# First full version of the embedding-gather, two-layer CIN and three-layer top tower kernel, hand-synchronised across five engines

A Trainium2 kernel in raw Bass, reviewed for correctness before it was run.

## The reference

~~~python
import numpy as np
import jax
import jax.numpy as jnp
def _softmax(x, axis=-1):
    return jax.nn.softmax(x, axis=axis)
def _gelu(x):
    return jax.nn.gelu(x, approximate=True)
def _silu(x):
    return jax.nn.silu(x)
def _sigmoid(x):
    return jax.nn.sigmoid(x)
def _layernorm(x, axis=-1, eps=1e-05):
    m = jnp.mean(x, axis=axis, keepdims=True)
    v = jnp.var(x, axis=axis, keepdims=True)
    return (x - m) / jnp.sqrt(v + eps)
def _scatter_add(tgt, idx, src, axis=0):
    return tgt.at[idx].add(src)
def _segment_sum(src, seg, n):
    return jax.ops.segment_sum(src, seg, n)
kernel_name = 'mk_dlrm_tower_d1_rec_r8_c971e3'
def setup_inputs(seed: int=0):
    np.random.seed(seed)
    _w = jnp.asarray
    def _rec_inputs():
        import jax
        import jax.numpy as jnp
        _tk = jax.random.key(seed)
        dense_ctx = jax.random.normal(jax.random.fold_in(_tk, 190), (512, 16), jnp.float32)
        ids = jnp.stack([jax.random.randint(jax.random.fold_in(_tk, 200 + f), (512,), 0, v, jnp.int32) for f, v in enumerate([12500, 1000, 1000, 12500, 125000, 125000, 125000, 12500, 1250, 12500, 12500, 125000, 125000, 1250, 12500, 125000, 12500, 1250, 1250, 125000, 1250, 1250, 1000, 1250, 1250, 1250, 1250, 1000, 1000, 1000, 1000, 1000])], axis=1)
        tbl_0 = 0.05 * jax.random.normal(jax.random.fold_in(_tk, 500 + 0), (12500, 32), jnp.float32)
        tbl_1 = 0.05 * jax.random.normal(jax.random.fold_in(_tk, 500 + 1), (1000, 32), jnp.float32)
        tbl_2 = 0.05 * jax.random.normal(jax.random.fold_in(_tk, 500 + 2), (1000, 32), jnp.float32)
        tbl_3 = 0.05 * jax.random.normal(jax.random.fold_in(_tk, 500 + 3), (12500, 32), jnp.float32)
        tbl_4 = 0.05 * jax.random.normal(jax.random.fold_in(_tk, 500 + 4), (125000, 32), jnp.float32)
        tbl_5 = 0.05 * jax.random.normal(jax.random.fold_in(_tk, 500 + 5), (125000, 32), jnp.float32)
        tbl_6 = 0.05 * jax.random.normal(jax.random.fold_in(_tk, 500 + 6), (125000, 32), jnp.float32)
        tbl_7 = 0.05 * jax.random.normal(jax.random.fold_in(_tk, 500 + 7), (12500, 32), jnp.float32)
        tbl_8 = 0.05 * jax.random.normal(jax.random.fold_in(_tk, 500 + 8), (1250, 32), jnp.float32)
        tbl_9 = 0.05 * jax.random.normal(jax.random.fold_in(_tk, 500 + 9), (12500, 32), jnp.float32)
        tbl_10 = 0.05 * jax.random.normal(jax.random.fold_in(_tk, 500 + 10), (12500, 32), jnp.float32)
        tbl_11 = 0.05 * jax.random.normal(jax.random.fold_in(_tk, 500 + 11), (125000, 32), jnp.float32)
        tbl_12 = 0.05 * jax.random.normal(jax.random.fold_in(_tk, 500 + 12), (125000, 32), jnp.float32)
        tbl_13 = 0.05 * jax.random.normal(jax.random.fold_in(_tk, 500 + 13), (1250, 32), jnp.float32)
        tbl_14 = 0.05 * jax.random.normal(jax.random.fold_in(_tk, 500 + 14), (12500, 32), jnp.float32)
        tbl_15 = 0.05 * jax.random.normal(jax.random.fold_in(_tk, 500 + 15), (125000, 32), jnp.float32)
        tbl_16 = 0.05 * jax.random.normal(jax.random.fold_in(_tk, 500 + 16), (12500, 32), jnp.float32)
        tbl_17 = 0.05 * jax.random.normal(jax.random.fold_in(_tk, 500 + 17), (1250, 32), jnp.float32)
        tbl_18 = 0.05 * jax.random.normal(jax.random.fold_in(_tk, 500 + 18), (1250, 32), jnp.float32)
        tbl_19 = 0.05 * jax.random.normal(jax.random.fold_in(_tk, 500 + 19), (125000, 32), jnp.float32)
        tbl_20 = 0.05 * jax.random.normal(jax.random.fold_in(_tk, 500 + 20), (1250, 32), jnp.float32)
        tbl_21 = 0.05 * jax.random.normal(jax.random.fold_in(_tk, 500 + 21), (1250, 32), jnp.float32)
        tbl_22 = 0.05 * jax.random.normal(jax.random.fold_in(_tk, 500 + 22), (1000, 32), jnp.float32)
        tbl_23 = 0.05 * jax.random.normal(jax.random.fold_in(_tk, 500 + 23), (1250, 32), jnp.float32)
        tbl_24 = 0.05 * jax.random.normal(jax.random.fold_in(_tk, 500 + 24), (1250, 32), jnp.float32)
        tbl_25 = 0.05 * jax.random.normal(jax.random.fold_in(_tk, 500 + 25), (1250, 32), jnp.float32)
        tbl_26 = 0.05 * jax.random.normal(jax.random.fold_in(_tk, 500 + 26), (1250, 32), jnp.float32)
        tbl_27 = 0.05 * jax.random.normal(jax.random.fold_in(_tk, 500 + 27), (1000, 32), jnp.float32)
        tbl_28 = 0.05 * jax.random.normal(jax.random.fold_in(_tk, 500 + 28), (1000, 32), jnp.float32)
        tbl_29 = 0.05 * jax.random.normal(jax.random.fold_in(_tk, 500 + 29), (1000, 32), jnp.float32)
        tbl_30 = 0.05 * jax.random.normal(jax.random.fold_in(_tk, 500 + 30), (1000, 32), jnp.float32)
        tbl_31 = 0.05 * jax.random.normal(jax.random.fold_in(_tk, 500 + 31), (1000, 32), jnp.float32)
        _rk = jax.random.fold_in(_tk, 7)
        W_top1 = 0.0606339 * jax.random.normal(jax.random.fold_in(_tk, 801), (272, 512), jnp.float32)
        W_top2 = 0.0441942 * jax.random.normal(jax.random.fold_in(_tk, 802), (512, 256), jnp.float32)
        W_top3 = 0.0625 * jax.random.normal(jax.random.fold_in(_tk, 803), (256, 1), jnp.float32)
        b_top1 = jnp.zeros((512,), jnp.float32)
        b_top2 = jnp.zeros((256,), jnp.float32)
        return (dense_ctx, ids, tbl_0, tbl_1, tbl_2, tbl_3, tbl_4, tbl_5, tbl_6, tbl_7, tbl_8, tbl_9, tbl_10, tbl_11, tbl_12, tbl_13, tbl_14, tbl_15, tbl_16, tbl_17, tbl_18, tbl_19, tbl_20, tbl_21, tbl_22, tbl_23, tbl_24, tbl_25, tbl_26, tbl_27, tbl_28, tbl_29, tbl_30, tbl_31, W_top1, b_top1, W_top2, b_top2, W_top3)
    dense_ctx, ids, tbl_0, tbl_1, tbl_2, tbl_3, tbl_4, tbl_5, tbl_6, tbl_7, tbl_8, tbl_9, tbl_10, tbl_11, tbl_12, tbl_13, tbl_14, tbl_15, tbl_16, tbl_17, tbl_18, tbl_19, tbl_20, tbl_21, tbl_22, tbl_23, tbl_24, tbl_25, tbl_26, tbl_27, tbl_28, tbl_29, tbl_30, tbl_31, W_top1, b_top1, W_top2, b_top2, W_top3 = _rec_inputs()
    def _L0_rec_setup():
        import jax, jax.numpy as jnp
        import numpy as np
        B, F, D = (512, 32, 32)
        LAYER_SIZE = [128, 128]
        def _cin_forward(inputs, filters):
            x0 = inputs
            prev = inputs
            outs = []
            for W in filters:
                z = jnp.einsum('bhd,bmd->bhmd', x0, prev)
                b, h, m, d = z.shape
                z = z.reshape(b, h * m, d)
                cur = jnp.einsum('bpd,pn->bnd', z, W[0])
                cur = jax.nn.relu(cur)
                prev = cur
                outs.append(cur)
            result = jnp.concatenate(outs, axis=1)
            return jnp.sum(result, axis=-1)
        key = jax.random.key(seed)
        k1, k2, k3 = jax.random.split(key, 3)
        inputs = jax.random.normal(k1, (B, F, D), dtype=jnp.float32)
        field_nums = [F] + LAYER_SIZE
        filter_0 = jax.random.normal(k2, (1, field_nums[0] * field_nums[0], field_nums[1]), dtype=jnp.float32) * 0.05
        filter_1 = jax.random.normal(k3, (1, field_nums[0] * field_nums[1], field_nums[2]), dtype=jnp.float32) * 0.05
        return {'inputs': inputs, 'filter_0': filter_0, 'filter_1': filter_1}
    _L0_rec_all = _L0_rec_setup()
    _L0_rec_in = {k: v for k, v in _L0_rec_all.items() if k in ('filter_0', 'filter_1')}
    del _L0_rec_all
    return {'dense_ctx': dense_ctx, 'ids': ids, 'tbl_0': tbl_0, 'tbl_1': tbl_1, 'tbl_2': tbl_2, 'tbl_3': tbl_3, 'tbl_4': tbl_4, 'tbl_5': tbl_5, 'tbl_6': tbl_6, 'tbl_7': tbl_7, 'tbl_8': tbl_8, 'tbl_9': tbl_9, 'tbl_10': tbl_10, 'tbl_11': tbl_11, 'tbl_12': tbl_12, 'tbl_13': tbl_13, 'tbl_14': tbl_14, 'tbl_15': tbl_15, 'tbl_16': tbl_16, 'tbl_17': tbl_17, 'tbl_18': tbl_18, 'tbl_19': tbl_19, 'tbl_20': tbl_20, 'tbl_21': tbl_21, 'tbl_22': tbl_22, 'tbl_23': tbl_23, 'tbl_24': tbl_24, 'tbl_25': tbl_25, 'tbl_26': tbl_26, 'tbl_27': tbl_27, 'tbl_28': tbl_28, 'tbl_29': tbl_29, 'tbl_30': tbl_30, 'tbl_31': tbl_31, 'W_top1': W_top1, 'b_top1': b_top1, 'W_top2': W_top2, 'b_top2': b_top2, 'W_top3': W_top3, 'L0_rec_filter_0': _L0_rec_in['filter_0'], 'L0_rec_filter_1': _L0_rec_in['filter_1']}
def reference(dense_ctx, ids, tbl_0, tbl_1, tbl_2, tbl_3, tbl_4, tbl_5, tbl_6, tbl_7, tbl_8, tbl_9, tbl_10, tbl_11, tbl_12, tbl_13, tbl_14, tbl_15, tbl_16, tbl_17, tbl_18, tbl_19, tbl_20, tbl_21, tbl_22, tbl_23, tbl_24, tbl_25, tbl_26, tbl_27, tbl_28, tbl_29, tbl_30, tbl_31, W_top1, b_top1, W_top2, b_top2, W_top3, L0_rec_filter_0, L0_rec_filter_1):
    import jax
    import jax.numpy as jnp
    def _L0_rec_ref(inputs, filter_0, filter_1):
        import jax, jax.numpy as jnp
        import numpy as np
        B, F, D = (512, 32, 32)
        LAYER_SIZE = [128, 128]
        def _cin_forward(inputs, filters):
            x0 = inputs
            prev = inputs
            outs = []
            for W in filters:
                z = jnp.einsum('bhd,bmd->bhmd', x0, prev)
                b, h, m, d = z.shape
                z = z.reshape(b, h * m, d)
                cur = jnp.einsum('bpd,pn->bnd', z, W[0])
                cur = jax.nn.relu(cur)
                prev = cur
                outs.append(cur)
            result = jnp.concatenate(outs, axis=1)
            return jnp.sum(result, axis=-1)
        return _cin_forward(inputs, (filter_0, filter_1))
    e = jnp.stack([tbl_0[ids[:, 0]], tbl_1[ids[:, 1]], tbl_2[ids[:, 2]], tbl_3[ids[:, 3]], tbl_4[ids[:, 4]], tbl_5[ids[:, 5]], tbl_6[ids[:, 6]], tbl_7[ids[:, 7]], tbl_8[ids[:, 8]], tbl_9[ids[:, 9]], tbl_10[ids[:, 10]], tbl_11[ids[:, 11]], tbl_12[ids[:, 12]], tbl_13[ids[:, 13]], tbl_14[ids[:, 14]], tbl_15[ids[:, 15]], tbl_16[ids[:, 16]], tbl_17[ids[:, 17]], tbl_18[ids[:, 18]], tbl_19[ids[:, 19]], tbl_20[ids[:, 20]], tbl_21[ids[:, 21]], tbl_22[ids[:, 22]], tbl_23[ids[:, 23]], tbl_24[ids[:, 24]], tbl_25[ids[:, 25]], tbl_26[ids[:, 26]], tbl_27[ids[:, 27]], tbl_28[ids[:, 28]], tbl_29[ids[:, 29]], tbl_30[ids[:, 30]], tbl_31[ids[:, 31]]], axis=1)
    z = _L0_rec_ref(e, L0_rec_filter_0, L0_rec_filter_1)
    z = z.reshape(z.shape[0], -1)
    h = jnp.concatenate([z, dense_ctx], axis=1)
    h = jnp.maximum(h @ W_top1 + b_top1, 0.0)
    h = jnp.maximum(h @ W_top2 + b_top2, 0.0)
    y = h @ W_top3
    return y
_drawn_inputs = setup_inputs
def setup_inputs(seed=0):
    import zlib
    import numpy as np
    out = dict(_drawn_inputs(seed))
    spreads = {'b_top1': (0.0, 0.445), 'b_top2': (0.0, 0.437)}
    factors = {'tbl_0': 6.132,
     'tbl_1': 6.308,
     'tbl_2': 5.912,
     'tbl_3': 6.229,
     'tbl_4': 6.08,
     'tbl_5': 6.271,
     'tbl_6': 6.047,
     'tbl_7': 6.535,
     'tbl_8': 6.326,
     'tbl_9': 6.358,
     'tbl_10': 5.761,
     'tbl_11': 5.741,
     'tbl_12': 5.93,
     'tbl_13': 6.235,
     'tbl_14': 6.155,
     'tbl_15': 5.934,
     'tbl_16': 6.493,
     'tbl_17': 5.96,
     'tbl_18': 6.221,
     'tbl_19': 6.171,
     'tbl_20': 6.118,
     'tbl_21': 6.441,
     'tbl_22': 6.325,
     'tbl_23': 6.15,
     'tbl_24': 6.643,
     'tbl_25': 5.828,
     'tbl_26': 5.627,
     'tbl_27': 6.107,
     'tbl_28': 6.39,
     'tbl_29': 6.087,
     'tbl_30': 6.054,
     'tbl_31': 5.908,
     'L0_rec_filter_1': 8.0}
    for name, (base, spread) in spreads.items():
        noise = np.random.default_rng([zlib.crc32(name.encode()), seed]).standard_normal(out[name].shape)
        drawn = base * np.exp(spread * noise) if base else spread * noise
        out[name] = jnp.asarray(drawn.astype(out[name].dtype))
    for name, factor in factors.items():
        out[name] = (out[name] * factor).astype(out[name].dtype)
    return out
~~~

## The kernel

A first version; none has passed the check yet.

The kernel gathers 32 embedding fields per row, turns them feature-major on TensorE, and runs both CIN layers over 32 strips of 512 columns. Layer 1 uses the symmetry of the field products, so 17 cyclic shifts with folded weights replace the 1024 pairs. Layer 2 streams products through a four-slot ring into accumulating matmuls. Relu-summed maps collect in `acc`, are pooled over the embedding dimension, and pass through the dense top layers. Explicit semaphores let DMA, DVE, ACT and PE work on neighbouring strips at once.

~~~python
from contextlib import ExitStack
import concourse.bass as bass
from concourse import mybir
F32 = mybir.dt.float32
I32 = mybir.dt.int32
U32 = mybir.dt.uint32
ALU = mybir.AluOpType
ACT = mybir.ActivationFunctionType
AX = mybir.AxisListType
P = 128
FIELDS = 32
DIM = 32
MAPS = 128
GROUPS = 4
PER_GROUP = DIM // GROUPS
HALF = PER_GROUP // 2
COLS = HALF * P
HQ, HI = 8, 4
MQ, MJ = 16, 8
SHIFTS = 16
ST = 4
RING = 4
DMA = 16
def build_cin_tower(nc: bass.Bass, dense_t, ids, tables, w_top1, b_top1, w_top2, b_top2, w_top3,
                    w0_wide, w0_tall, w1, identity, out):
    B = ids.shape[0]
    TILES = B // P
    STRIPS = TILES * 2 * GROUPS
    CTX = dense_t.shape[0]
    N1, N2 = w_top1.shape[1], w_top2.shape[1]
    M1, M2 = N1 // P, N2 // P
    x_rows = nc.dram_tensor("x_rows", [STRIPS, 2 * FIELDS, COLS], F32).ap()
    cur0_rows = nc.dram_tensor("cur0_rows", [2, MAPS, COLS], F32).ap()
    with ExitStack() as ctx:
        def sb(name, shape, dt=F32):
            return ctx.enter_context(nc.sbuf_tensor(name, shape, dt))
        def psum(name, shape):
            return ctx.enter_context(nc.psum_tensor(name, shape, F32))
        def sem(name):
            return ctx.enter_context(nc.semaphore(name))
        ids_sb = sb("ids_sb", [P, TILES, FIELDS], I32)
        emb = sb("emb", [P, TILES, FIELDS, DIM])
        ident = sb("ident", [P, P])
        xt = sb("xt", [P, 2, COLS])
        w0 = sb("w0", [P, ST, MAPS])
        w0_last = sb("w0_last", [SHIFTS, MAPS])
        w1_sb = sb("w1_sb", [P, HI, MJ, MAPS])
        x_shift = sb("x_shift", [P, 2, ST, COLS])
        x_four = sb("x_four", [P, 2, COLS])
        x_far = sb("x_far", [SHIFTS, 2, COLS])
        x_rep = sb("x_rep", [P, 2, HI, COLS])
        cur0 = sb("cur0", [P, 2, COLS])
        cur0_rep = sb("cur0_rep", [P, 2, MJ, COLS])
        z0 = sb("z0", [P, ST, COLS])
        z0_last = sb("z0_last", [SHIFTS, COLS])
        z1 = sb("z1", [P, RING, HI, COLS])
        acc = sb("acc", [P, 2, TILES, COLS])
        pooled = sb("pooled", [P, 2, B])
        ctx_sb = sb("ctx_sb", [CTX, B])
        wt1 = sb("wt1", [P, 2, N1])
        wt1_ctx = sb("wt1_ctx", [CTX, N1])
        wt2 = sb("wt2", [P, M1, N2])
        wt3 = sb("wt3", [P, M2])
        bt1 = sb("bt1", [P, M1])
        bt2 = sb("bt2", [P, M2])
        w0a, w0b = z1[:, 0, :, 0:MAPS], z1[:, 1, :, 0:MAPS]
        w0a_last, w0b_last = z1[0:SHIFTS, 2, 0, 0:MAPS], z1[0:SHIFTS, 2, 1, 0:MAPS]
        h1, h2, y_sb = z1[:, 0, 0:M1, 0:B], z1[:, 1, 0:M2, 0:B], z1[0:1, 2, 0, 0:B]
        ps_x = psum("ps_x", [P, 2, COLS])
        ps0 = psum("ps0", [P, 2, COLS])
        ps1 = psum("ps1", [P, 2, COLS])
        ps_top = psum("ps_top", [P, 2, COLS])
        ids_in = sem("ids_in")
        ident_in = sem("ident_in")
        w0_in = sem("w0_in")
        w1_in = sem("w1_in")
        top_in = sem("top_in")
        gathered = [sem(f"gathered{t}") for t in range(TILES)]
        w0_ready = sem("w0_ready")
        x_turned = sem("x_turned")
        x_copied = sem("x_copied")
        x_stored = [sem(f"x_stored{s}") for s in range(2)]
        shift_in = [sem(f"shift_in{s}") for s in range(2)]
        rep_in = [sem(f"rep_in{s}") for s in range(2)]
        cur0_rep_in = [sem(f"cur0_rep_in{s}") for s in range(2)]
        z0_ready = sem("z0_ready")
        l0_done = sem("l0_done")
        cur0_ready = sem("cur0_ready")
        cur0_stored = sem("cur0_stored")
        z1_ready = sem("z1_ready")
        z1_used = sem("z1_used")
        acc0_done = sem("acc0_done")
        acc1_done = sem("acc1_done")
        acc_zeroed = sem("acc_zeroed")
        pooled_ready = sem("pooled_ready")
        top_sum = sem("top_sum")
        top_act = sem("top_act")
        y_stored = sem("y_stored")
        block = ctx.enter_context(nc.Block())
        @block.gpsimd
        def _(pool):
            pool.wait_ge(ids_in, DMA)
            for t in range(TILES):
                for f in range(FIELDS):
                    nc.gpsimd.indirect_dma_start(
                        out=emb[:, t, f, :], out_offset=None, in_=tables[f],
                        in_offset=bass.IndirectOffsetOnAxis(
                            ap=ids_sb[:, t, f:f + 1].bitcast(U32), axis=0),
                    ).then_inc(gathered[t], DMA)
        @block.sync
        def _(sp):
            def store_x(half_tile, s):
                sp.wait_ge(x_copied, half_tile + 1)
                for twice in range(2):
                    for g in range(GROUPS):
                        sp.dma_start(
                            x_rows[half_tile * GROUPS + g, twice * FIELDS:(twice + 1) * FIELDS, :],
                            xt[g:P:GROUPS, s, :]).then_inc(x_stored[s], DMA)
            def copy_cur0(a, s):
                sp.wait_ge(cur0_ready, a + 1)
                sp.dma_start(cur0_rows[s], cur0[:, s, :]).then_inc(cur0_stored, DMA)
                sp.wait_ge(cur0_stored, (a + 1) * DMA)
                rows = cur0_rows[s].rearrange("(q j) c -> q (j c)", j=MJ)
                sp.dma_start(
                    cur0_rep[:, s].rearrange("p j c -> p (j c)"),
                    rows.unsqueeze(0).to_broadcast([HQ, MQ, MJ * COLS]),
                ).then_inc(cur0_rep_in[s], DMA)
            sp.dma_start(ids_sb[:], ids.rearrange("(t p) f -> p t f", p=P)).then_inc(ids_in, DMA)
            sp.dma_start(ident[:], identity).then_inc(ident_in, DMA)
            for sq in range(SHIFTS // ST):
                for a, src in ((w0a, w0_wide), (w0b, w0_tall)):
                    wide = src is w0_wide
                    step_h = (2 * FIELDS + 1) if wide else (FIELDS + 1)
                    step_s = 1 if wide else FIELDS
                    sp.dma_start(
                        a[sq * FIELDS:(sq + 1) * FIELDS],
                        bass.AP(src.tensor, ST * sq * step_s * MAPS,
                                [[step_h * MAPS, FIELDS], [step_s * MAPS, ST], [1, MAPS]]),
                    ).then_inc(w0_in, DMA)
            for a, src, step_h, step_s in ((w0a_last, w0_wide, 2 * FIELDS + 1, 1),
                                           (w0b_last, w0_tall, FIELDS + 1, FIELDS)):
                sp.dma_start(a, bass.AP(src.tensor, SHIFTS * step_s * MAPS,
                                           [[step_h * MAPS, SHIFTS], [1, MAPS]])).then_inc(w0_in, DMA)
            w1_v = w1.rearrange("o (hq i mq jm) n -> (o hq) mq i (jm n)", hq=HQ, i=HI, mq=MQ)
            for hq in range(HQ):
                sp.dma_start(w1_sb[hq * MQ:(hq + 1) * MQ].rearrange("p i j n -> p i (j n)"),
                             w1_v[hq]).then_inc(w1_in, DMA)
            store_x(0, 0)
            store_x(1, 1)
            copy_cur0(0, 0)
            copy_cur0(1, 1)
            with sp.Fori(0, 2) as k:
                copy_cur0(2 * k + 2, 0)
                copy_cur0(2 * k + 3, 1)
            for half_tile in range(2, 2 * TILES):
                store_x(half_tile, half_tile % 2)
            sp.dma_start(ctx_sb[:], dense_t).then_inc(top_in, DMA)
            sp.dma_start(wt1[:], w_top1[0:2 * P].rearrange("(k p) n -> p k n", p=P)).then_inc(top_in, DMA)
            sp.dma_start(wt1_ctx[:], w_top1[2 * P:2 * P + CTX]).then_inc(top_in, DMA)
            sp.dma_start(wt2[:], w_top2.rearrange("(k p) n -> p k n", p=P)).then_inc(top_in, DMA)
            with nc.allow_non_contiguous_dma(reason="a few hundred bias and column words"):
                sp.dma_start(wt3[:], w_top3.rearrange("(k p) o -> p (k o)", p=P)).then_inc(top_in, DMA)
                sp.dma_start(bt1[:], b_top1.rearrange("(k p) -> p k", p=P)).then_inc(top_in, DMA)
                sp.dma_start(bt2[:], b_top2.rearrange("(k p) -> p k", p=P)).then_inc(top_in, DMA)
            with sp.Fori(3, STRIPS // 2) as k:
                copy_cur0(2 * k, 0)
                copy_cur0(2 * k + 1, 1)
            sp.wait_ge(top_act, M1 + M2 + 1)
            sp.dma_start(out.rearrange("b o -> o b"), y_sb).then_inc(y_stored, DMA)
            sp.wait_ge(y_stored, DMA)
        @block.scalar
        def _(act):
            def wait_stored(s, fillings):
                act.wait_ge(x_stored[s], fillings * 2 * GROUPS * DMA)
            def copy_x(t, s, first):
                act.wait_ge(x_turned, 2 * t + s + 1)
                if not first:
                    wait_stored(s, t)
                nc.scalar.copy(xt[:, s, :], ps_x[:, s, :]).then_inc(x_copied, 1)
            def load_shift(a, s):
                rows = bass.ds(a, 1)
                src = x_rows[rows]
                for sq in range(SHIFTS // ST):
                    lo = x_rows[rows, ST * sq:ST * sq + 1, :].rearrange("o f c -> (o f) c")
                    run = bass.AP(lo.tensor, lo.offset, [[COLS, FIELDS], [1, ST * COLS]])
                    act.dma_start(x_shift[sq * FIELDS:(sq + 1) * FIELDS, s].rearrange("p t c -> p (t c)"),
                                  run).then_inc(shift_in[s], DMA)
                act.dma_start(x_four[:, s, :], src[:, 0:FIELDS, :].to_broadcast(
                    [SHIFTS // ST, FIELDS, COLS])).then_inc(shift_in[s], DMA)
                act.dma_start(x_far[:, s, :], src[:, SHIFTS:FIELDS, :].rearrange(
                    "o f c -> (o f) c")).then_inc(shift_in[s], DMA)
            def load_rep(a, s):
                lo = x_rows[bass.ds(a, 1), 0:1, :].rearrange("o f c -> (o f) c")
                act.dma_start(x_rep[:, s].rearrange("p i c -> p (i c)"),
                              bass.AP(lo.tensor, lo.offset,
                                      [[HI * COLS, HQ], [0, MQ], [1, HI * COLS]])).then_inc(rep_in[s], DMA)
            def step(a, s, next_shift=True, first=False):
                if next_shift:
                    act.wait_ge(z0_ready, a + 1)
                    load_shift(a + 2, s)
                if not first:
                    act.wait_ge(z1_ready, (a - 1) * MJ)
                    act.wait_ge(cur0_stored, (a - 1) * DMA)
                    act.wait_ge(acc0_done, a - 1)
                load_rep(a, s)
                act.wait_ge(l0_done, a + 1)
                nc.scalar.activation(cur0[:, s, :], ps0[:, s, :], ACT.Relu).then_inc(cur0_ready, 1)
            copy_x(0, 0, True)
            copy_x(0, 1, True)
            wait_stored(0, 1)
            wait_stored(1, 1)
            load_shift(0, 0)
            load_shift(1, 1)
            step(0, 0, first=True)
            step(1, 1, first=True)
            with act.Fori(0, 2) as k:
                step(2 * k + 2, 0)
                step(2 * k + 3, 1)
            with act.Fori(1, TILES) as t:
                copy_x(t, 0, False)
                copy_x(t, 1, False)
            wait_stored(0, TILES)
            wait_stored(1, TILES)
            with act.Fori(3, STRIPS // 2 - 1) as k:
                step(2 * k, 0)
                step(2 * k + 1, 1)
            step(STRIPS - 2, 0, next_shift=False)
            step(STRIPS - 1, 1, next_shift=False)
            act.wait_ge(top_in, 7 * DMA)
            for m in range(M1):
                act.wait_ge(top_sum, m + 1)
                nc.scalar.activation(h1[:, m, :], ps_top[:, m % 2, 0:B], ACT.Relu,
                                     bias=bt1[:, m:m + 1]).then_inc(top_act, 1)
            for m in range(M2):
                act.wait_ge(top_sum, M1 + m + 1)
                nc.scalar.activation(h2[:, m, :], ps_top[:, m % 2, 0:B], ACT.Relu,
                                     bias=bt2[:, m:m + 1]).then_inc(top_act, 1)
            act.wait_ge(top_sum, M1 + M2 + 1)
            nc.scalar.copy(y_sb, ps_top[0:1, 0, 0:B]).then_inc(top_act, 1)
        @block.vector
        def _(dve):
            def layer1_products(a, s, turn, first=False):
                dve.wait_ge(shift_in[s], (turn + 1) * (SHIFTS // ST + 2) * DMA)
                if not first:
                    dve.wait_ge(l0_done, a)
                nc.vector.tensor_tensor(
                    z0[:], x_shift[:, s], x_four[:, s].unsqueeze(1).to_broadcast([P, ST, COLS]), ALU.mult)
                nc.vector.tensor_tensor(z0_last[:], x_four[0:SHIFTS, s], x_far[:, s],
                                        ALU.mult).then_inc(z0_ready, 1)
            def layer2_product(c, s, j, first=False):
                if not (first and j < RING):
                    dve.wait_ge(z1_used, c * MJ + j - RING + 1)
                nc.vector.tensor_tensor(
                    z1[:, j % RING], x_rep[:, s], cur0_rep[:, s, j].unsqueeze(1).to_broadcast([P, HI, COLS]),
                    ALU.mult).then_inc(z1_ready, 1)
            def add_layer(layer, c, s, done, ready):
                dve.wait_ge(ready, c + 1 if layer == 0 else (c + 1) * MJ)
                dve.wait_ge(done, c)
                tile = acc[:, layer, bass.ds(c // (2 * GROUPS), 1), :].rearrange("p o c -> p (o c)")
                src = (cur0 if layer == 0 else ps1)[:, s, :]
                nc.vector.scalar_tensor_tensor(out=tile, in0=src, scalar=0.0, in1=tile,
                                               op0=ALU.max, op1=ALU.add).then_inc(done, 1)
            def step(a, s, turn, first=False, last=False):
                if not last:
                    layer1_products(a, s, turn)
                turn_c = turn if s == 1 else turn - 1
                c, sc = a - 1, 1 - s
                dve.wait_ge(rep_in[sc], (turn_c + 1) * DMA)
                dve.wait_ge(cur0_rep_in[sc], (turn_c + 1) * DMA)
                for j in range(MJ):
                    layer2_product(c, sc, j, first)
                    if j == RING and not first:
                        add_layer(1, a - 2, s, acc1_done, z1_used)
                    if j == RING + 1 and not last:
                        add_layer(0, a, s, acc0_done, cur0_ready)
            nc.vector.memset(acc[:], 0.0).then_inc(acc_zeroed, 1)
            dve.wait_ge(w0_in, (2 * SHIFTS // ST + 2) * DMA)
            nc.vector.memset(w0b[0:FIELDS, 0, :], 0.0).then_inc(acc_zeroed, 1)
            dve.wait_ge(acc_zeroed, 2)
            nc.vector.tensor_tensor(w0[:], w0a, w0b, ALU.add).then_inc(w0_ready, 1)
            nc.vector.tensor_tensor(w0_last[:], w0a_last, w0b_last, ALU.add).then_inc(w0_ready, 1)
            layer1_products(0, 0, 0, first=True)
            dve.wait_ge(cur0_ready, 1)
            nc.vector.tensor_copy(acc[:, 0, 0, :], cur0[:, 0, :]).then_inc(acc0_done, 1)
            step(1, 1, 0, first=True)
            with dve.Fori(1, STRIPS // 2) as k:
                step(2 * k, 0, k)
                step(2 * k + 1, 1, k)
            step(STRIPS, 0, STRIPS // 2, last=True)
            add_layer(1, STRIPS - 1, 1, acc1_done, z1_used)
            dve.wait_ge(acc0_done, STRIPS)
            dve.wait_ge(acc1_done, STRIPS)
            for layer in range(2):
                nc.vector.tensor_reduce(
                    pooled[:, layer, :].rearrange("p (t b) -> p t b", b=P),
                    acc[:, layer].rearrange("p t (d b) -> p t b d", b=P), AX.X,
                    ALU.add).then_inc(pooled_ready, 1)
        @block.tensor
        def _(pe):
            def turn_x(half_tile):
                t, half = half_tile // 2, half_tile % 2
                src = emb[:, t].rearrange("p f (g e) -> p e (f g)", g=GROUPS)
                if half_tile >= 2:
                    pe.wait_ge(x_copied, half_tile - 1)
                for e in range(HALF):
                    last = nc.tensor.transpose(ps_x[:, half, e * P:(e + 1) * P],
                                               src[:, half * HALF + e], ident[:])
                last.then_inc(x_turned, 1)
            def layer1(a, s, first=False):
                pe.wait_ge(z0_ready, a + 1)
                if not first:
                    pe.wait_ge(cur0_ready, a - 1)
                for t in range(ST):
                    nc.tensor.matmul(ps0[:, s, :], w0[:, t, :], z0[:, t, :], start=(t == 0), stop=False)
                nc.tensor.matmul(ps0[:, s, :], w0_last[:], z0_last[:], start=False,
                                 stop=True).then_inc(l0_done, 1)
            def layer2(c, s, first=False):
                if not first:
                    pe.wait_ge(acc1_done, c - 1)
                for j in range(MJ):
                    pe.wait_ge(z1_ready, c * MJ + j + 1)
                    for i in range(HI):
                        last = nc.tensor.matmul(ps1[:, s, :], w1_sb[:, i, j, :], z1[:, j % RING, i, :],
                                                start=(j == 0 and i == 0), stop=(j == MJ - 1 and i == HI - 1))
                    last.then_inc(z1_used, 1)
            def half_pair(k):
                layer1(2 * k + 1, 1)
                layer2(2 * k, 0)
            def pair(k):
                half_pair(k)
                layer1(2 * k + 2, 0)
                layer2(2 * k + 1, 1)
            pe.wait_ge(ident_in, DMA)
            pe.wait_ge(gathered[0], FIELDS * DMA)
            turn_x(0)
            turn_x(1)
            pe.wait_ge(w0_ready, 2)
            layer1(0, 0, first=True)
            pe.wait_ge(w1_in, HQ * DMA)
            layer1(1, 1, first=True)
            layer2(0, 0, first=True)
            layer1(2, 0)
            layer2(1, 1, first=True)
            pair(1)
            half_pair(2)
            for t in range(1, TILES):
                pe.wait_ge(gathered[t], FIELDS * DMA)
                turn_x(2 * t)
                turn_x(2 * t + 1)
            layer1(6, 0)
            layer2(5, 1)
            with pe.Fori(3, STRIPS // 2 - 1) as k:
                pair(k)
            layer1(STRIPS - 1, 1)
            layer2(STRIPS - 2, 0)
            layer2(STRIPS - 1, 1)
            pe.wait_ge(top_in, 7 * DMA)
            pe.wait_ge(pooled_ready, 2)
            for m in range(M1):
                cols = slice(m * P, (m + 1) * P)
                if m >= 2:
                    pe.wait_ge(top_act, m - 1)
                bank = ps_top[:, m % 2, 0:B]
                nc.tensor.matmul(bank, wt1[:, 0, cols], pooled[:, 0, :], start=True, stop=False)
                nc.tensor.matmul(bank, wt1[:, 1, cols], pooled[:, 1, :], start=False, stop=False)
                nc.tensor.matmul(bank, wt1_ctx[:, cols], ctx_sb[:], start=False, stop=True).then_inc(top_sum, 1)
            for m in range(M2):
                pe.wait_ge(top_act, M1)
                for k in range(M1):
                    last = nc.tensor.matmul(ps_top[:, m % 2, 0:B], wt2[:, k, m * P:(m + 1) * P], h1[:, k, :],
                                            start=(k == 0), stop=(k == M1 - 1))
                last.then_inc(top_sum, 1)
            pe.wait_ge(top_act, M1 + M2)
            for k in range(M2):
                last = nc.tensor.matmul(ps_top[0:1, 0, 0:B], wt3[:, k:k + 1], h2[:, k, :],
                                        start=(k == 0), stop=(k == M2 - 1))
            last.then_inc(top_sum, 1)
def kernel(**inputs):
    import numpy as np
    import concourse.bacc as bacc
    from concourse.bass_utils import run_bass_kernel_spmd
    nc = bacc.Bacc("TRN2", target_bir_lowering=False, num_devices=1)
    arrays = {}
    def dram_in(name, a):
        a = np.ascontiguousarray(a)
        arrays[name] = a
        return nc.dram_tensor(name, a.shape, mybir.dt.from_np(a.dtype), kind="ExternalInput").ap()
    filter_0 = np.asarray(inputs["L0_rec_filter_0"]).reshape(FIELDS, FIELDS, MAPS)
    dense_t = dram_in("dense_t", np.asarray(inputs["dense_ctx"]).T)
    ids = dram_in("ids_in", inputs["ids"])
    tables = [dram_in(f"tbl_{f}", inputs[f"tbl_{f}"]) for f in range(FIELDS)]
    top = [dram_in(n, inputs[n]) for n in ("W_top1", "b_top1", "W_top2", "b_top2", "W_top3")]
    w0_wide = dram_in("w0_wide", np.concatenate([filter_0, filter_0], axis=1))
    w0_tall = dram_in("w0_tall", np.concatenate([filter_0, filter_0], axis=0))
    w1 = dram_in("w1", inputs["L0_rec_filter_1"])
    identity = dram_in("identity", np.eye(P, dtype=np.float32))
    out = nc.dram_tensor("y", (inputs["ids"].shape[0], 1), F32, kind="ExternalOutput").ap()
    build_cin_tower(nc, dense_t, ids, tables, *top, w0_wide, w0_tall, w1, identity, out)
    r = run_bass_kernel_spmd(nc, [arrays], core_ids=[0])
    return r.results[0]["y"]
~~~

## The check

The check is the build for the chip, then a run in the instruction-level simulator with its race detector on. The run must end, and the outputs must be finite and agree with the reference within bounds. The ways it can end:

A. it passes
B. a data race: two accesses to the same memory (SBUF, PSUM or DRAM) that nothing orders, a PSUM bank conflict among them
C. a semaphore race: a wait that different increments can meet, or an increment or clear that is not ordered with a wait and can change what the wait sees
D. deadlock or hang: instructions wait on each other for ever, whether the build finds the cycle, the simulator stops, or the run times out
E. NaN or inf turns up in an output or on the way
F. wrong values: finite, but they differ from the reference by more than the check allows
G. a read of memory that was never written or still holds another tile's data, or an access out of bounds
H. the build refuses the kernel: no space, an operand or instruction that the hardware rules do not allow, or a check of the builder such as low-precision accumulation
I. the chip stops the program with an error

## The review, before the run

**Space.** The SBUF tensors sum to 194,080 B per partition, under the roughly 208 KiB that the Trainium skill's SBUF page gives as usable. The four PSUM tensors take two banks each, exactly eight. Every matmul output is at most 512 fp32 columns.

**Layer 1 algebra.** `w0_wide` with step 65 gives W[h,h+s], and `w0_tall` with step 33 plus 32·s gives W[h+s,h]. Shift 0 is halved by the memset of `w0b[0:FIELDS, 0, :]`, and shift 16 uses only 16 rows. The highest `x_rows` row read is 12+31+3=46 of 64, and both 32-row copies are stored. Safe.

**Layer 2 layout.** Partition hq·16+mq holds x rows hq·4+i and cur0 rows mq·8+j, which matches the `w1` rearrange (h·128+m). Safe.

**Shift buffers.** `load_shift(a + 2, s)` waits `z0_ready` ≥ a+1, after the products that read the slot. Six DMAs give 96 per turn, which equals the DVE wait. The next batch starts only after that wait has passed, so partial increments cannot satisfy it.

**`z0`.** It is single-buffered. DVE waits `l0_done` ≥ a and PE waits `z0_ready` ≥ a+1. The increment sits on the second DVE instruction, and in-order completion covers the first.

**`cur0`, `x_rep`, `cur0_rep`, `cur0_rows`.** Step a waits `z1_ready` ≥ (a-1)·8, `cur0_stored` ≥ (a-1)·16 and `acc0_done` ≥ a-1, so every reader of strip a-2 has finished. SP's reuse of `cur0_rows[s]` and `cur0_rep` follows through `cur0_ready`. The DRAM round trip waits on `cur0_stored` before it reads back.

**`z1` ring.** Product n waits `z1_used` ≥ n-3, so the use of n-4 is complete. The weight staging in slots 0–2 is read before `w0_ready`, and the first product follows `cur0_ready`, which depends on it. `h1`, `h2` and `y_sb` alias the ring only after `top_sum`, when all layer 2 matmuls are complete.

**PSUM.** For `ps0`, PE waits `cur0_ready` ≥ a-1. For `ps1`, PE waits `acc1_done` ≥ c-1. For `ps_x`, PE waits `x_copied` ≥ half_tile-1. For `ps_top`, PE waits `top_act` ≥ m-1. Each is the release of the previous user of that bank, and concurrent users are on the other bank.

**DVE read-after-write.** The VectorE page of the Trainium skill says the drain does not protect dependent reads. `add_layer` waits on its own `done` count, the memsets are waited at 2, and pooling waits for 32 on both counters.

**Deadlock, at the transition.** PE finishes layer2(4), turns tiles 1–3, then runs layer1(6). `turn_x(4)` needs `x_copied` ≥ 3, so ACT must leave step(5). That needs `z1_ready` ≥ 32, `acc0_done` ≥ 4 and `l0_done` ≥ 6, all issued before the turns. SP needs `cur0_ready` ≥ 6 before `store_x(2)`, and step(5) supplies it. DVE can stall at product 44 (c=5, j=4) until PE returns; nothing in the turns needs that product.

**Deadlock, at the tail.** Strip 31's add waits `z1_used` ≥ 256, which is 32·8. The shift loads end at strip 31.

**Top layers.** The pooled order is layer 0, layer 1, context, as in the reference. `top_in` reaches 7·16, `top_sum` 7 and `top_act` 7, matching the waits. All arithmetic is fp32.

**Least trust.** The builder's handling of dynamic addressing deserves it: `bass.AP(lo.tensor, lo.offset, ...)` must carry the runtime strip offset, and `bass.ds(c // (2 * GROUPS), 1)` needs a runtime floor division. Several DMAs also pair a `[128, n]` destination with an `[8, 16, n]` or `[4, 32, n]` source, and `"o f c -> (o f) c"` merges a size-one dimension. The counts look sound if these build, so a refusal is the main alternative.

Chances: A 63%, B 7%, C 3%, D 4%, E 1%, F 4%, G 2%, H 15%, I 1%.

Forecast: A

## The result

The version passed the check.

## Why

The only evidence is this one passing run; no earlier try and no run with a part left out is shown. The orders below are counted from the code, and every slip named is not run.

**Transition after the first tile.** SP does `copy_cur0` for strips 0 to 5, then `store_x(2)`. ACT does its steps up to `step(5)`, then the `copy_x` loop. PE finishes `layer2(4)`, then turns the other tiles. `store_x(2)` waits for `x_copied` ≥ 3, which ACT gives only after `step(5)`. That step needs `z1_ready` ≥ 32, `cur0_stored` ≥ 64, `acc0_done` ≥ 4 and `l0_done` ≥ 6, and none of these needs work behind the turns. If SP's later `store_x` calls stood before its `copy_cur0` loop, SP would wait at `store_x(2)`. DVE would then wait in `step(3)` for `cur0_rep_in[0]` ≥ 32, which only SP's later `copy_cur0(2, 0)` gives, and ACT in `step(4)` for `z0_ready` ≥ 5, which DVE gives after that: a deadlock.

**`xt` and `x_rows`.** One `store_x` raises `x_stored[s]` by 8·16 = 128. `wait_stored(s, t)` before the copy means all stores of the previous filling are done. The first shift loads follow `wait_stored(0, 1)` and `wait_stored(1, 1)`. Strips 8 and later are loaded only after `wait_stored(0, TILES)` and its twin, at 512. Without the wait in `copy_x`, ACT could overwrite `xt` during a store.

**The `z1` ring.** `dve.wait_ge(z1_used, c * MJ + j - RING + 1)` makes product n wait for n-3 uses, so the use of product n-4 in the same slot is over. Without the `+ 1`, PE might still be reading that slot.

**Strip buffers.** `act.wait_ge(z1_ready, (a - 1) * MJ)` says every product of strip a-2 is done. This frees `x_rep[s]`. It also shows that the copy of strip a-2 into `cur0_rep[s]` has landed, so SP may reuse `cur0_rows[s]` after `cur0_ready`. The waits on `cur0_stored` and `acc0_done` cover the two readers of `cur0[s]`.

**PSUM.** `pe.wait_ge(acc1_done, c - 1)` releases the `ps1` bank after strip c-2 was added; `pe.wait_ge(cur0_ready, a - 1)` does the same for `ps0`. One less in either would no longer prove by itself that the bank's last read is over before a `start=True` matmul writes it, though `z0_ready` ≥ a+1 and `z1_ready` ≥ 8c+1 also come later in DVE's order than a wait for that read (`ps0`) or the read itself (`ps1`). Each accumulation group has a bank to itself. The four transposes into one `ps_x` bank do not accumulate.

**DMA counts.** `shift_in[s]` takes six DMAs, 96 per turn, as DVE waits. `load_shift(a + 2, s)` follows `z0_ready` ≥ a+1, so two batches never share the count in flight. `copy_cur0` waits for its own store before it reads the row back and before another store is issued.

**Values.** Shifts 0 to 15 over 32 rows and shift 16 over 16 rows name each unordered pair once. `w0a + w0b` joins the two weights, and the memset of `w0b[0:FIELDS, 0, :]` keeps the diagonal from counting twice. Adding all 32 rows at shift 16 would double those pairs.

**The tail.** The add for strip 31 waits for 32·8 = 256 uses. Pooling waits for 32 on both add counters.

The run does not show how near the error is to its bound or which of the waits are needed. The builder accepted the run-time strip offset and `c // (2 * GROUPS)`; how it lowers them is not shown.

## On a chip

No chip run is shown. `z0` is released by the increment on the second of two DVE instructions, while the VectorE page of the Trainium skill calls the drain between instructions no data-visibility fence, so a chip run has still to show that all of `z0` is visible to TensorE then. The groups of matmuls with an increment on the last one stand better, since the TensorE page reports completion in program order.

## The review in hindsight

The forecast was right. A step worth copying was the deadlock trace: it listed what `step(5)` needs, "`z1_ready` ≥ 32, `acc0_done` ≥ 4 and `l0_done` ≥ 6, all issued before the turns", and put the stall of DVE at product 44 outside that chain. The ring and bank counts, each reduced to a strip or product number, closed most of B.

Two places were closed too quickly. The review never follows `xt`, or the stores into `x_rows` against the later shift loads; of `x_rows` it checks the highest row read and that both copies are stored. The 128 increments per `store_x` and the calls to `wait_stored` settle this, but they had to be counted. For `z0` it says "in-order completion covers the first" without support, although it cites in another paragraph that the drain does not protect dependent reads. The simulator accepted the pattern; a chip run is not shown.

The place it trusted least, run-time addressing and unequal DMA shapes, got through the build. Leaving 15% on H was fair, since no line of the kernel could settle it.

## What to carry to other kernels

When double-buffered strips are synchronised by hand, turn each wait into the number of the strip or product whose last use it proves, and do so for every buffer, DRAM scratch included. Where work of another kind is placed between two stretches of a loop, list what each engine has issued before that point and check that no wait there needs work behind it. When several DMAs share a semaphore, wait for the whole batch and show that the next batch cannot start earlier; the DMA page of the Trainium skill reports stale reads where two in-flight DMAs shared one count.
